# A change to a kernel

A Trainium2 kernel in Tile. Each change is traced through the code before it is run; then its result is given, and at the end why.

## The kernel

This version passes the check below.

~~~python
from contextlib import ExitStack
import concourse.bass as bass
import concourse.tile as tile
from concourse import mybir
from concourse.bass import ds, ts
from concourse.masks import make_identity
from concourse._compat import with_exitstack
F32 = mybir.dt.float32
BF16 = mybir.dt.bfloat16
I8 = mybir.dt.int8
I32 = mybir.dt.int32
AF = mybir.ActivationFunctionType
ALU = mybir.AluOpType
AX = mybir.AxisListType
P = 128
T = 512
LN_EPS = 1e-05
Q_EPS = 1e-06
ROUND = 12582912.0
DIAG_STATES = [1, 4, 9, 13]
PREP_AT = dict(
    stats=(-19, -17, -15, -13),
    aggregate=(-18, -16, -14, -12),
    rstd=-11,
    norm=(5, 6, 7, 8),
    xnt_pe=(10, 12, 14, 16),
    xnt_act=(11, 13, 15, 17),
    xp_pe=(18, 19, 20, 22),
    xp_act=23,
    bt_pe=24,
    bt_act=25,
    dt_pe=(27, 29, 31, 33),
    softplus=(28, 30, 32, 34),
    dlt_pe=(36, 38, 40, 42),
    du=(37, 39, 41, 43),
)
POST_AT = dict(
    load=(0, 6),
    residual=(8, 10, 12, 13),
    stats=(15, 18, 20, 22),
    aggregate=(16, 19, 21, 23),
    rstd=23,
    norm=(29, 31, 33, 34),
    amax=(33, 36),
    scales=37,
    inverses=41,
    add_bias=(39, 43),
    rnd=(46, 47, 48, 49),
    q_pe=(50, 53, 59, 65),
    q_act=(52, 55, 61, 67),
    o_pe=(56, 62, 68, 71),
    o_out=(58, 64, 70, 73),
    add_x1=(65, 74),
    store=(71, 80),
)
LATE_AT = dict(
    load=(0, 6),
    residual=(8, 10, 12, 13),
    stats=(15, 18, 20, 22),
    aggregate=(16, 19, 21, 23),
    rstd=23,
    norm=(25, 27, 29, 30),
    amax=(28, 31),
    scales=33,
    inverses=36,
    add_bias=(35, 39),
    rnd=(37, 38, 39, 40),
    q_pe=(38, 41, 47, 53),
    q_act=(40, 43, 49, 55),
    o_pe=(44, 50, 56, 59),
    o_out=(46, 52, 58, 61),
    add_x1=(53, 61),
    store=(60, 66),
)
SKIP_AT = (45, 47, 49, 51)
EXP_NONE = (28, 29, 30, 31, 32, 33, 34)
EXP_TWO = (23, 25, 35, 36, 37, 39, 41)
@with_exitstack
def kernel_body(
    ctx: ExitStack,
    tc: tile.TileContext,
    x: bass.AP,
    a_log: bass.AP,
    d_skip: bass.AP,
    xproj_t: bass.AP,
    dtproj_t: bass.AP,
    dt_b: bass.AP,
    wq_t: bass.AP,
    w_scale: bass.AP,
    bias: bass.AP,
    out: bass.AP,
):
    nc = tc.nc
    B, L, DM = x.shape
    N = a_log.shape[1]
    R = dtproj_t.shape[0]
    E = xproj_t.shape[1]
    OUT = w_scale.shape[0]
    ND = DM // P
    NT = T // P
    G = 4
    NG = N // G
    NPAIR = N // 2
    CPB = L // T
    NCHUNK = B * CPB
    assert OUT == T == DM
    xf = x.flatten_outer_dims().rearrange("(k c p) d -> k p c d", p=P, c=NT)
    of = out.flatten_outer_dims()
    const = ctx.enter_context(tc.tile_pool(name="const", bufs=1))
    xpool = ctx.enter_context(tc.tile_pool(name="xp", bufs=3))
    chan = ctx.enter_context(tc.tile_pool(name="chan", bufs=2))
    bcp = ctx.enter_context(tc.tile_pool(name="bc", bufs=3))
    work = ctx.enter_context(tc.tile_pool(name="work", bufs=2))
    small = ctx.enter_context(tc.tile_pool(name="small", bufs=6))
    dram = ctx.enter_context(tc.tile_pool(name="dram", bufs=2, space=bass.MemoryType.DRAM))
    diagd = ctx.enter_context(tc.tile_pool(name="diagd", bufs=1, space=bass.MemoryType.DRAM))
    ps_y = ctx.enter_context(tc.tile_pool(name="ps_y", bufs=1, space=bass.MemoryType.PSUM))
    ps_b = ctx.enter_context(tc.tile_pool(name="ps_b", bufs=3, space=bass.MemoryType.PSUM))
    ps_m = ctx.enter_context(tc.tile_pool(name="ps_m", bufs=1, space=bass.MemoryType.PSUM))
    pin = tc.keep_in_program_order
    xn = {}
    def load_x(k):
        t = xpool.tile([P, NT, DM], F32, tag="x", name=f"x_{k}")
        pin(nc.sync.dma_start(out=t, in_=xf[k]))
        xn[k] = t
    x_0 = xpool.tile([P, NT, DM], F32, tag="x", name="x_0")
    for i in range(NT):
        pin(nc.sync.dma_start(out=x_0[:, i, :], in_=xf[0][:, i, :]))
    xn[0] = x_0
    ident = const.tile([P, P], F32, name="ident")
    make_identity(nc, ident)
    alog_sb = const.tile([P, ND, N], F32, name="alog_sb")
    pin(nc.scalar.dma_start(out=alog_sb, in_=a_log.rearrange("(c p) n -> p c n", p=P)))
    xproj_sb = const.tile([P, ND, E], F32, name="xproj_sb")
    pin(nc.scalar.dma_start(out=xproj_sb, in_=xproj_t.rearrange("(c p) e -> p c e", p=P)))
    dtproj_sb = const.tile([P, DM], F32, name="dtproj_sb")
    pin(nc.gpsimd.memset(dtproj_sb, 0.0))
    pin(nc.scalar.dma_start(out=dtproj_sb[:R], in_=dtproj_t))
    xp = const.tile([P, T], F32, name="xp")
    pin(nc.gpsimd.memset(xp, 0.0))
    dtb_sb = const.tile([P, ND], F32, name="dtb_sb")
    pin(nc.scalar.dma_start(out=dtb_sb, in_=dt_b.rearrange("(c p) -> p c", p=P)))
    dsk_sb = const.tile([P, ND], F32, name="dsk_sb")
    pin(nc.scalar.dma_start(out=dsk_sb, in_=d_skip.rearrange("(c p) -> p c", p=P)))
    if NCHUNK > 1:
        load_x(1)
    wq_i32 = work.tile([P, ND, OUT // 4], I32, tag="hc", bufs=3, name="wq_i32")
    pin(nc.sync.dma_start(out=wq_i32, in_=wq_t.rearrange("(c p) o -> p c o", p=P)))
    nhalf = const.tile([P, NT], F32, name="nhalf")
    pin(nc.gpsimd.memset(nhalf, -0.5))
    zeros = work.tile([P, T], F32, tag="hc", bufs=3, name="zeros")
    pin(nc.vector.memset(zeros, 0.0))
    a_exp = const.tile([P, ND, N], F32, name="a_exp")
    pin(nc.scalar.activation(a_exp, alog_sb, AF.Exp))
    warm = small.tile([P, NT], F32, tag="warm", bufs=1, name="warm")
    pin(nc.scalar.activation(warm, nhalf, AF.Softplus))
    a_neg = const.tile([P, ND, N], F32, name="a_neg")
    diag_d = const.tile([P, ND, P], F32, name="diag_d")
    wq_sb = const.tile([P, ND, OUT], BF16, name="wq_sb")
    ws_b = const.tile([P, OUT], F32, name="ws_b")
    bias_b = const.tile([P, OUT], F32, name="bias_b")
    state = [const.tile([P, ND], F32, name=f"state_{n}") for n in range(N)]
    DIAG = DIAG_STATES
    dg_dram = [diagd.tile([len(DIAG), P, NT, P], F32, name=f"dg_{j}") for j in range(2)]
    def is_diag(k, n):
        return n in DIAG or (k == 0 and n == 0)
    def zero_diagonals(j):
        for i in range(len(DIAG)):
            pin(nc.sync.dma_start(out=dg_dram[j][i], in_=zeros.rearrange("p (i t) -> p i t", t=P)))
    def late_constants():
        pin(nc.vector.tensor_scalar(a_neg, a_exp, -1.0, None, ALU.mult))
    def gpsimd_constants():
        for d in range(ND):
            pin(
                nc.gpsimd.tensor_scalar(
                    diag_d[:, d, :], ident, dsk_sb[:, d : d + 1], None, ALU.mult
                )
            )
        pin(nc.gpsimd.tensor_copy(wq_sb, wq_i32.bitcast(I8)))
    SLOTS = N * ND
    xn_t, delta, b_t = {}, {}, {}
    cts, bcs = {}, {}
    sts = {}
    mvs, nmrs, rstds, x1, zs, qts = {}, {}, {}, {}, {}, {}
    das, pbs, bts, hs, hcs, ys = {}, {}, {}, {}, {}, {}
    def stats(key, i, n, src):
        if i == 0:
            mvs[key] = small.tile([P, n, 2], F32, tag=f"mv{n}", name=f"mv_{key}")
        st = small.tile([P, 6], F32, tag="st", name=f"st_{key}_{i}")
        pin(nc.vector.bn_stats(st, src))
        sts[key, i] = st
    def aggregate(key, i):
        pin(nc.vector.bn_aggr(mvs[key][:, i, :], sts.pop((key, i))))
    def rstd_of(key, n):
        ve = small.tile([P, n], F32, tag="ve", name=f"ve_{key}")
        pin(nc.gpsimd.tensor_scalar(ve, mvs[key][:, :, 1], LN_EPS, None, ALU.add))
        rstd = small.tile([P, n], F32, tag="rstd", name=f"rstd_{key}")
        pin(nc.gpsimd.tensor_tensor(rstd, ve, nhalf[:, :n], ALU.pow))
        nm = small.tile([P, n], F32, tag="nm", name=f"nm_{key}")
        pin(nc.gpsimd.tensor_scalar(nm, mvs.pop(key)[:, :, 0], -1.0, None, ALU.mult))
        nmr = small.tile([P, n], F32, tag="nmr", name=f"nmr_{key}")
        pin(nc.gpsimd.tensor_tensor(nmr, nm, rstd, ALU.mult))
        nmrs[key], rstds[key] = nmr, rstd
    def store_diagonals(k):
        dg = dg_dram[k % 2]
        for j, n in enumerate(DIAG):
            pin(
                nc.sync.dma_start(
                    out=bass.AP(
                        tensor=dg.tensor,
                        offset=dg.offset + j * P * NT * P,
                        ap=[[NT * P + 1, P], [P, NT]],
                    ),
                    in_=b_t[k][:, :, n],
                )
            )
    def misc(name):
        return ps_m.tile([P, T], F32, tag="ps", name=name)
    def prep(k):
        key = f"a{k}"
        st = {}
        def norm(i):
            pin(
                nc.scalar.activation(
                    xn[k][:, i, :],
                    xn[k][:, i, :],
                    AF.Identity,
                    bias=nmrs[key][:, i : i + 1],
                    scale=rstds[key][:, i : i + 1],
                )
            )
        def xnt_pe(d):
            pt = misc(f"pxn_{k}_{d}")
            for i in range(NT):
                pin(nc.tensor.transpose(pt[:, ts(i, P)], xn[k][:, i, ts(d, P)], ident))
            st["pt", d] = pt
        def xnt_act(d):
            if d == 0:
                xn_t[k] = chan.tile([P, ND, T], F32, tag="xnT", name=f"xnT_{k}")
            pin(nc.scalar.copy(xn_t[k][:, d, :], st.pop(("pt", d))))
        def xp_pe(d):
            if d == 0:
                st["pp"] = misc(f"pxp_{k}")
            pin(
                nc.tensor.matmul(
                    st["pp"][:E],
                    lhsT=xproj_sb[:, d, :],
                    rhs=xn_t[k][:, d, :],
                    start=(d == 0),
                    stop=(d == ND - 1),
                )
            )
        def xp_act():
            pin(nc.scalar.copy(xp[:E], st.pop("pp")[:E]))
            bc = dram.tile([N, T], F32, tag="bc", name=f"bc_{k}")
            pin(nc.sync.dma_start(out=bc, in_=xp[R + N : E]))
            bcs[k] = bc
        def bt_pe():
            pt = misc(f"pbt_{k}")
            for i in range(NT):
                pin(
                    nc.tensor.transpose(
                        pt[:, ds(i * E, E)], xp[:E, ts(i, P)], ident[:E, :E]
                    )
                )
            st["pbt"] = pt
        def bt_act():
            t = chan.tile([P, NT, N], F32, tag="BT", name=f"BT_{k}")
            pin(
                nc.scalar.copy(
                    t, st.pop("pbt")[:, : NT * E].rearrange("p (i e) -> p i e", e=E)[:, :, R : R + N]
                )
            )
            b_t[k] = t
            store_diagonals(k)
        def dt_pe(d):
            pd = misc(f"pdt_{k}_{d}")
            pin(
                nc.tensor.matmul(
                    pd, lhsT=dtproj_sb[:, ts(d, P)], rhs=xp, start=True, stop=True
                )
            )
            st["pd", d] = pd
        def softplus(d):
            if d == 0:
                delta[k] = chan.tile([P, ND, T], F32, tag="delta", name=f"delta_{k}")
            pin(
                nc.scalar.activation(
                    delta[k][:, d, :], st.pop(("pd", d)), AF.Softplus, bias=dtb_sb[:, d : d + 1]
                )
            )
        def dlt_pe(i):
            pt = misc(f"pdl_{k}_{i}")
            for d in range(ND):
                pin(nc.tensor.transpose(pt[:, ts(d, P)], delta[k][:, d, ts(i, P)], ident))
            st["pdl", i] = pt
        def du(i):
            t = xn[k][:, i, :]
            pin(nc.vector.tensor_tensor(t, st.pop(("pdl", i)), t, ALU.mult))
        at = PREP_AT
        each = dict(
            stats=lambda i: stats(key, i, NT, xn[k][:, i, :]),
            aggregate=lambda i: aggregate(key, i),
            norm=norm,
            xnt_pe=xnt_pe,
            xnt_act=xnt_act,
            xp_pe=xp_pe,
            dt_pe=dt_pe,
            softplus=softplus,
            dlt_pe=dlt_pe,
            du=du,
        )
        once = dict(rstd=lambda: rstd_of(key, NT), xp_act=xp_act, bt_pe=bt_pe, bt_act=bt_act)
        steps = []
        for name, step in each.items():
            for i, slot in enumerate(at[name]):
                steps.append((slot, lambda step=step, i=i: step(i)))
        for name, step in once.items():
            steps.append((at[name], step))
        return sorted(steps, key=lambda at: at[0])
    def prep_first(second):
        x = xn[0]
        mv = small.tile([P, NT, 2], F32, tag=f"mv{NT}", name="mv_0")
        ve = small.tile([P, NT], F32, tag="ve", name="ve_0")
        rstd = small.tile([P, NT], F32, tag="rstd", name="rstd_0")
        nmr = small.tile([P, NT], F32, tag="nmr", name="nmr_0")
        xnt = chan.tile([P, ND, T], F32, tag="xnT", name="xnT_0")
        xn_t[0] = xnt
        dl = chan.tile([P, ND, T], F32, tag="delta", name="delta_0")
        delta[0] = dl
        bt = chan.tile([P, NT, N], F32, tag="BT", name="BT_0")
        b_t[0] = bt
        pts, pps = {}, {}
        def measure(i):
            st = small.tile([P, 6], F32, tag="st", name=f"st_0_{i}")
            pin(nc.vector.bn_stats(st, x[:, i, :]))
            pin(nc.vector.bn_aggr(mv[:, i, :], st))
            one = slice(i, i + 1)
            pin(nc.vector.tensor_scalar(ve[:, one], mv[:, i, 1:2], LN_EPS, None, ALU.add))
            pin(nc.gpsimd.tensor_tensor(rstd[:, one], ve[:, one], nhalf[:, one], ALU.pow))
        def norm(i):
            one = slice(i, i + 1)
            pin(
                nc.vector.tensor_scalar(
                    nmr[:, one], mv[:, i, 0:1], -1.0, rstd[:, one], ALU.mult, ALU.mult
                )
            )
            pin(
                nc.scalar.activation(
                    x[:, i, :], x[:, i, :], AF.Identity, bias=nmr[:, one], scale=rstd[:, one]
                )
            )
        def turn(i):
            pt = ps_b.tile([P, T], F32, tag="b", name=f"pxn_0_{i}")
            for d in range(ND):
                pin(nc.tensor.transpose(pt[:, ts(d, P)], x[:, i, ts(d, P)], ident))
            pts[i] = pt
        def turned(i):
            pin(
                nc.scalar.copy(
                    xnt[:, :, ts(i, P)], pts.pop(i).rearrange("p (d t) -> p d t", t=P)
                )
            )
        def project(i):
            pp = misc(f"pxp_0_{i}")
            for d in range(ND):
                pin(
                    nc.tensor.matmul(
                        pp[:E, :P],
                        lhsT=xproj_sb[:, d, :],
                        rhs=xnt[:, d, ts(i, P)],
                        start=(d == 0),
                        stop=(d == ND - 1),
                    )
                )
            pin(nc.vector.tensor_copy(xp[:E, ts(i, P)], pp[:E, :P]))
        def dt(i):
            for d in range(ND):
                if i == 0:
                    pps[d] = ps_y.tile([P, T], F32, tag=f"y{d}", name=f"pdt_0_{d}")
                pin(
                    nc.tensor.matmul(
                        pps[d][:, ts(i, P)],
                        lhsT=dtproj_sb[:, ts(d, P)],
                        rhs=xp[:, ts(i, P)],
                        start=True,
                        stop=True,
                    )
                )
        pw = misc("pwarm")
        for _ in range(9):
            pin(nc.tensor.matmul(pw[:, :P], lhsT=ident, rhs=ident, start=True, stop=True))
        measure(0)
        measure(1)
        norm(0)
        turn(0)
        measure(2)
        norm(1)
        turn(1)
        turned(0)
        measure(3)
        norm(2)
        turn(2)
        turned(1)
        late_constants()
        norm(3)
        project(0)
        turn(3)
        turned(2)
        turned(3)
        project(1)
        dt(0)
        project(2)
        dt(1)
        project(3)
        dt(2)
        bc = dram.tile([N, T], F32, tag="bc", name="bc_0")
        pin(nc.sync.dma_start(out=bc, in_=xp[R + N : E]))
        bcs[0] = bc
        for step in second[:4]:
            step()
        dt(3)
        pbt = ps_b.tile([P, T], F32, tag="b", name="pbt_0")
        for i in range(NT):
            pin(nc.tensor.transpose(pbt[:, ds(i * E, E)], xp[:E, ts(i, P)], ident[:E, :E]))
        pin(
            nc.vector.tensor_copy(
                bt, pbt[:, : NT * E].rearrange("p (i e) -> p i e", e=E)[:, :, R : R + N]
            )
        )
        load_c(0)
        for s in range(2):
            bts[s] = work.tile([P, NT, P], F32, tag="dg", bufs=2, name=f"dg_0_{s}")
            for i in range(NT):
                pin(
                    nc.gpsimd.tensor_scalar(
                        bts[s][:, i, :], ident, bt[:, i, s : s + 1], None, ALU.mult
                    )
                )
        for d in range(ND):
            pin(
                nc.scalar.activation(
                    dl[:, d, :], pps[d], AF.Softplus, bias=dtb_sb[:, d : d + 1]
                )
            )
            pt = ps_b.tile([P, T], F32, tag="b", name=f"pdl_0_{d}")
            for i in range(NT):
                pin(nc.tensor.transpose(pt[:, ts(i, P)], dl[:, d, ts(i, P)], ident))
            t = x[:, :, ts(d, P)]
            pin(nc.vector.tensor_tensor(t, pt.rearrange("p (i d) -> p i d", d=P), t, ALU.mult))
            if d in (1, 2):
                b_pe(d - 1)
        for step in second[4:]:
            step()
        gpsimd_constants()
        zero_diagonals(0)
        store_diagonals(0)
        pin(nc.sync.dma_start(out=ws_b, in_=w_scale.partition_broadcast(P)))
        pin(nc.sync.dma_start(out=bias_b, in_=bias.partition_broadcast(P)))
        zero_diagonals(1)
    def post(k):
        key = f"f{k}"
        st = {}
        def load(j):
            t = work.tile([P, 2, DM], F32, tag="x1", bufs=3, name=f"x1_{k}_{j}")
            pin(nc.sync.dma_start(out=t, in_=xf[k][:, ds(2 * j, 2), :]))
            x1[k, j] = t
        def x1_of(i):
            return x1[k, i // 2][:, i % 2, :]
        def residual(i):
            pin(nc.vector.tensor_tensor(x1_of(i), ys.pop((k, i)), x1_of(i), ALU.add))
        def norm(i):
            if i == 0:
                zs[k] = work.tile([P, NT, DM], F32, tag="z", bufs=1, name=f"z_{k}")
            pin(
                nc.scalar.activation(
                    zs[k][:, i, :],
                    x1_of(i),
                    AF.Identity,
                    bias=nmrs[key][:, i : i + 1],
                    scale=rstds[key][:, i : i + 1],
                )
            )
        def add_bias(j):
            t = x1[k, j]
            b = bias_b.unsqueeze(1).to_broadcast([P, 2, OUT])
            pin(nc.gpsimd.tensor_tensor(t, t, b, ALU.add))
        def amax(j):
            if j == 0:
                st["am"] = small.tile([P, NT], F32, tag="am", name=f"am_{k}")
            two = slice(2 * j, 2 * j + 2)
            pin(
                nc.vector.tensor_reduce(
                    st["am"][:, two], zs[k][:, two, :], AX.X, ALU.max, apply_absolute_value=True
                )
            )
        def scales():
            xs = small.tile([P, NT], F32, tag="xs", name=f"xs_{k}")
            pin(nc.gpsimd.tensor_scalar(xs, st["am"], Q_EPS, 1.0 / 127.0, ALU.max, ALU.mult))
            st["xs"] = xs
        def inverses():
            rs = small.tile([P, NT], F32, tag="rs", name=f"rs_{k}")
            pin(nc.vector.reciprocal(rs, st["xs"]))
            st["rs"] = rs
        def rnd(i):
            z = zs[k][:, i, :]
            pin(nc.scalar.activation(z, z, AF.Copy, bias=ROUND, scale=st["rs"][:, i : i + 1]))
        def q_pe(i):
            pz = misc(f"pz_{k}_{i}")
            for d in range(ND):
                pin(nc.tensor.transpose(pz[:, ts(d, P)], zs[k][:, i, ts(d, P)], ident))
            st["pz", i] = pz
        def q_act(i):
            qt = work.tile([P, ND, P], BF16, tag="qT", name=f"qT_{k}_{i}")
            pin(
                nc.scalar.activation(
                    qt, st.pop(("pz", i)).rearrange("p (d t) -> p d t", t=P), AF.Copy, bias=-ROUND
                )
            )
            qts[i] = qt
        def o_pe(i):
            po = misc(f"po_{k}_{i}")
            qt = qts.pop(i)
            for d in range(ND):
                pin(
                    nc.tensor.matmul(
                        po, lhsT=qt[:, d, :], rhs=wq_sb[:, d, :], start=(d == 0), stop=(d == ND - 1)
                    )
                )
            st["po", i] = po
        def o_out(i):
            pin(
                nc.vector.scalar_tensor_tensor(
                    zs[k][:, i, :],
                    st.pop(("po", i)),
                    st["xs"][:, i : i + 1],
                    ws_b,
                    ALU.mult,
                    ALU.mult,
                )
            )
        def add_x1(j):
            o = zs[k][:, ds(2 * j, 2), :]
            pin(nc.gpsimd.tensor_tensor(o, o, x1.pop((k, j)), ALU.add))
        def store(j):
            pin(
                nc.sync.dma_start(
                    out=of[ds(k * T + 2 * j * P, 2 * P), :].rearrange("(c p) d -> p c d", p=P),
                    in_=zs[k][:, ds(2 * j, 2), :],
                )
            )
        at = POST_AT if k < NCHUNK - 2 else LATE_AT
        each = dict(
            residual=residual,
            stats=lambda i: stats(key, i, NT, x1_of(i)),
            aggregate=lambda i: aggregate(key, i),
            norm=norm,
            rnd=rnd,
            q_pe=q_pe,
            q_act=q_act,
            o_pe=o_pe,
            o_out=o_out,
        )
        pair = dict(load=load, amax=amax, add_bias=add_bias, add_x1=add_x1, store=store)
        once = dict(rstd=lambda: rstd_of(key, NT), scales=scales, inverses=inverses)
        steps = []
        for name, step in (each | pair).items():
            for i, slot in enumerate(at[name]):
                steps.append((slot, lambda step=step, i=i: step(i)))
        for name, step in once.items():
            steps.append((at[name], step))
        return sorted(steps, key=lambda at: at[0])
    LAST = NCHUNK * N
    def exp_unit(u):
        s, d = divmod(u, ND)
        if s >= LAST:
            return
        k, n = divmod(s, N)
        t = work.tile([P, T], F32, tag="da", bufs=10, name=f"da_{k}_{n}_{d}")
        pin(nc.scalar.activation(t, delta[k][:, d, :], AF.Exp, scale=a_neg[:, d, n : n + 1]))
        das[u] = t
    def bt_piece(s, i):
        if s >= LAST:
            return
        k, n = divmod(s, N)
        if is_diag(k, n):
            if i == 0:
                bts[s] = work.tile([P, NT, P], F32, tag="dg", bufs=2, name=f"dg_{k}_{n}")
                pin(nc.sync.dma_start(out=bts[s], in_=dg_dram[k % 2][DIAG.index(n)]))
            return
        if i == 0:
            bts[s] = work.tile([P, NT, DM], F32, tag="bT", bufs=3, name=f"bT_{k}_{n}")
        pin(
            nc.scalar.activation(
                bts[s][:, i, :], xn[k][:, i, :], AF.Copy, scale=b_t[k][:, i, n : n + 1]
            )
        )
    def b_pe(u):
        s, d = divmod(u, ND)
        if s >= LAST:
            return
        k, n = divmod(s, N)
        pb = ps_b.tile([P, T], F32, tag="b", name=f"pb_{k}_{n}_{d}")
        for i in range(NT):
            if is_diag(k, n):
                pin(
                    nc.tensor.matmul(
                        pb[:, ts(i, P)],
                        lhsT=xn[k][:, i, ts(d, P)],
                        rhs=bts[s][:, i, :],
                        start=True,
                        stop=True,
                    )
                )
            else:
                pin(nc.tensor.transpose(pb[:, ts(i, P)], bts[s][:, i, ts(d, P)], ident))
        pbs[u] = pb
    def scan(u):
        s, d = divmod(u, ND)
        k, n = divmod(s, N)
        if d == 0:
            hs[s] = work.tile([P, ND, T], F32, tag="h", bufs=3, name=f"h_{k}_{n}")
        pin(
            nc.vector.tensor_tensor_scan(
                hs[s][:, d, :],
                das.pop(u),
                pbs.pop(u),
                0.0 if k % CPB == 0 else state[n][:, d : d + 1],
                ALU.mult,
                ALU.add,
            )
        )
    def load_c(s):
        if s >= LAST:
            return
        k, n = divmod(s, N)
        t = bcp.tile([P, 2, T], F32, tag="c", name=f"c_{k}_{n}")
        pin(nc.sync.dma_start(out=t, in_=bcs[k][ds(n, 2), :].partition_broadcast(P)))
        cts[s // 2] = t
    def c_mult(s):
        if s < 0 or s >= LAST - 1:
            return
        k, n = divmod(s, N)
        h = hs.pop(s)
        if k % CPB != CPB - 1:
            pin(nc.gpsimd.tensor_copy(state[n], h[:, :, T - 1]))
        hc = work.tile([P, ND, T], F32, tag="hc", bufs=3, name=f"hc_{k}_{n}")
        c = cts[s // 2][:, n % 2, :]
        pin(nc.gpsimd.tensor_tensor(hc, h, c.unsqueeze(1).to_broadcast([P, ND, T]), ALU.mult))
        hcs[s] = hc
    def y_pe(s, i):
        if s < 0 or s >= LAST - 1:
            return
        k, n = divmod(s, N)
        if n == 0:
            y = ps_y.tile([P, DM], F32, tag=f"y{i}", name=f"y_{k}_{i}")
            ys[k, i] = y
        y = ys[k, i]
        for d in range(ND):
            pin(
                nc.tensor.matmul(
                    y[:, ts(d, P)],
                    lhsT=hcs[s][:, d, ts(i, P)],
                    rhs=ident,
                    is_transpose=True,
                    start=(n == 0 and d == 0),
                    stop=(n == N - 1 and d == ND - 1),
                    skip_group_check=True,
                )
            )
    def skip_pe(k, i):
        for d in range(ND):
            pin(
                nc.tensor.matmul(
                    ys[k, i][:, ts(d, P)],
                    lhsT=xn_t[k][:, d, ts(i, P)],
                    rhs=diag_d[:, d, :],
                    start=False,
                    stop=False,
                    skip_group_check=True,
                )
            )
    def finish():
        k, s = NCHUNK - 1, LAST - 1
        h = hs.pop(s)
        hc = work.tile([P, ND, T], F32, tag="hc", bufs=3, name=f"hc_{k}_{N - 1}")
        c = cts[s // 2][:, (N - 1) % 2, :]
        for d in range(ND):
            pin(nc.vector.tensor_tensor(hc[:, d, :], h[:, d, :], c, ALU.mult))
            for i in range(NT):
                pin(
                    nc.tensor.matmul(
                        ys[k, i][:, ts(d, P)],
                        lhsT=hc[:, d, ts(i, P)],
                        rhs=ident,
                        is_transpose=True,
                        start=False,
                        stop=(d == ND - 1),
                        skip_group_check=True,
                    )
                )
        mv = small.tile([P, NT, 2], F32, tag=f"mv{NT}", name="mv_last")
        am = small.tile([P, NT], F32, tag="am", name="am_last")
        xs = small.tile([P, NT], F32, tag="xs", name="xs_last")
        rs = small.tile([P, NT], F32, tag="rs", name="rs_last")
        ve = small.tile([P, NT], F32, tag="ve", name="ve_last")
        rstd = small.tile([P, NT], F32, tag="rstd", name="rstd_last")
        nmr = small.tile([P, NT], F32, tag="nmr", name="nmr_last")
        z_all = work.tile([P, NT, DM], F32, tag="z", bufs=1, name="z_last")
        def x1_of(i):
            return x1[k, i // 2][:, i % 2, :]
        def measure(i):
            one = slice(i, i + 1)
            t = x1_of(i)
            pin(nc.vector.tensor_tensor(t, ys.pop((k, i)), t, ALU.add))
            st = small.tile([P, 6], F32, tag="st", name=f"st_last_{i}")
            pin(nc.vector.bn_stats(st, t))
            pin(nc.vector.bn_aggr(mv[:, i, :], st))
            pin(nc.vector.tensor_scalar(ve[:, one], mv[:, i, 1:2], LN_EPS, None, ALU.add))
            pin(nc.gpsimd.tensor_tensor(rstd[:, one], ve[:, one], nhalf[:, one], ALU.pow))
        def norm(i):
            one = slice(i, i + 1)
            pin(
                nc.vector.tensor_scalar(
                    nmr[:, one], mv[:, i, 0:1], -1.0, rstd[:, one], ALU.mult, ALU.mult
                )
            )
            pin(
                nc.scalar.activation(
                    z_all[:, i, :], x1_of(i), AF.Identity, bias=nmr[:, one], scale=rstd[:, one]
                )
            )
        def quantise(i):
            one = slice(i, i + 1)
            z = z_all[:, i, :]
            pin(
                nc.vector.tensor_reduce(
                    am[:, one], z, AX.X, ALU.max, apply_absolute_value=True
                )
            )
            pin(
                nc.vector.tensor_scalar(
                    xs[:, one], am[:, one], Q_EPS, 1.0 / 127.0, ALU.max, ALU.mult
                )
            )
            pin(nc.vector.reciprocal(rs[:, one], xs[:, one]))
            pin(nc.scalar.activation(z, z, AF.Copy, bias=ROUND, scale=rs[:, one]))
            pin(nc.gpsimd.tensor_tensor(x1_of(i), x1_of(i), bias_b, ALU.add))
            pz = ps_b.tile([P, T], F32, tag="b", name=f"pz_last_{i}")
            for d in range(ND):
                pin(nc.tensor.transpose(pz[:, ts(d, P)], z[:, ts(d, P)], ident))
            qt = work.tile([P, ND, P], BF16, tag="qT", name=f"qT_last_{i}")
            pin(
                nc.scalar.activation(
                    qt, pz.rearrange("p (d t) -> p d t", t=P), AF.Copy, bias=-ROUND
                )
            )
            po = ps_y.tile([P, T], F32, tag=f"y{i}", name=f"po_last_{i}")
            for d in range(ND):
                pin(
                    nc.tensor.matmul(
                        po, lhsT=qt[:, d, :], rhs=wq_sb[:, d, :], start=(d == 0), stop=(d == ND - 1)
                    )
                )
            return po
        def output(i, po):
            o = z_all[:, i, :]
            pin(
                nc.vector.scalar_tensor_tensor(
                    o, po, xs[:, i : i + 1], ws_b, ALU.mult, ALU.mult
                )
            )
            adder = nc.vector if i == NT - 1 else nc.gpsimd
            pin(adder.tensor_tensor(o, o, x1_of(i), ALU.add))
            pin(nc.sync.dma_start(out=of[ds(k * T + i * P, P), :], in_=o))
        pos = {}
        measure(0)
        measure(1)
        norm(0)
        measure(2)
        norm(1)
        pos[0] = quantise(0)
        measure(3)
        norm(2)
        pos[1] = quantise(1)
        norm(3)
        pos[2] = quantise(2)
        output(0, pos[0])
        pos[3] = quantise(3)
        for i in range(1, NT):
            output(i, pos[i])
    todo = [[] for _ in range((NCHUNK + 2) * SLOTS)]
    def plan(first, steps):
        for slot, step in steps:
            todo[first + slot].append(step)
    prep_of = [prep(k) for k in range(NCHUNK)]
    prep_first([step for slot, step in prep_of[1] if slot < 0] if NCHUNK > 1 else [])
    ahead = 7
    for u in range(ahead):
        exp_unit(u)
    for k in range(NCHUNK):
        plan(k * SLOTS, [(SKIP_AT[i], lambda k=k, i=i: skip_pe(k, i)) for i in range(NT)])
        if k < NCHUNK - 1:
            plan((k + 1) * SLOTS, post(k))
        if k + 1 < NCHUNK:
            plan(k * SLOTS, [at for at in prep_of[k + 1] if at[0] >= 0 or k > 0])
    for u in range(NCHUNK * SLOTS + 11):
        k, slot = divmod(u, SLOTS)
        s, d = divmod(u, ND)
        if d == 0:
            c_mult(s - 1)
            if s % 2 == 0:
                load_c(s + 2)
        for _ in range(0 if slot in EXP_NONE else 2 if slot in EXP_TWO else 1):
            exp_unit(ahead)
            ahead += 1
        if k < NCHUNK:
            bt_piece(s + 2, d)
            b_pe(u + 2)
            scan(u)
        y_pe(*divmod(u - 11, ND))
        for step in todo[u]:
            step()
        if slot == 2 and k + 2 < NCHUNK:
            load_x(k + 2)
        if k == NCHUNK - 1 and slot in (55, 62):
            j = (55, 62).index(slot)
            t = work.tile([P, 2, DM], F32, tag="x1", bufs=3, name=f"x1_{k}_{j}")
            pin(nc.sync.dma_start(out=t, in_=xf[k][:, ds(2 * j, 2), :]))
            x1[k, j] = t
    finish()
_OUT = "out_0_dram"
def kernel(
    L0_attn_x,
    L0_attn_A_log,
    L0_attn_D,
    L0_attn_x_proj_w,
    L0_attn_dt_proj_w,
    L0_attn_dt_proj_b,
    L0_ffn_weight_q,
    L0_ffn_weight_scale,
    L0_ffn_bias,
):
    import numpy as _np
    import concourse.bacc as _bacc
    from concourse.bass_utils import run_bass_kernel_spmd as _run
    given = {
        "x": _np.asarray(L0_attn_x),
        "a_log": _np.asarray(L0_attn_A_log),
        "d_skip": _np.asarray(L0_attn_D),
        "xproj_t": _np.asarray(L0_attn_x_proj_w).T,
        "dtproj_t": _np.asarray(L0_attn_dt_proj_w).T,
        "dt_b": _np.asarray(L0_attn_dt_proj_b),
        "wq_t": _np.ascontiguousarray(_np.asarray(L0_ffn_weight_q).T).view(_np.int32),
        "w_scale": _np.asarray(L0_ffn_weight_scale),
        "bias": _np.asarray(L0_ffn_bias),
    }
    nc = _bacc.Bacc("TRN2", target_bir_lowering=False, num_devices=1)
    arrays, args = {}, []
    for name, a in given.items():
        a = _np.ascontiguousarray(a)
        arrays[f"in_{name}_dram"] = a
        args.append(
            nc.dram_tensor(
                f"in_{name}_dram", a.shape, mybir.dt.from_np(a.dtype), kind="ExternalInput"
            ).ap()
        )
    shape = given["x"].shape
    args.append(nc.dram_tensor(_OUT, shape, F32, kind="ExternalOutput").ap())
    with tile.TileContext(nc) as tc:
        kernel_body(tc, *args)
    r = _run(nc, [arrays], core_ids=[0])
    return r.results[0][_OUT]
~~~

## The check

Each version is built for the chip and then run in the instruction-level simulator with its race detector on. The run must end, and the outputs must be finite and agree with the reference within bounds. A version can fail by a data race, a semaphore race, a deadlock, NaN or inf, wrong values, a read of memory that it has not written, or a refusal by the build. The simulator fills memory that was never written with NaN and refuses most reads of bytes that still belong to an earlier tile. Tile gives a tile its slot at its first write; tiles of one tag take their slots in the order in which the code first writes them, while other ready work may be reordered; a deadlock over slots is found when the kernel is built.

## Change 1, to the kernel above

~~~diff
--- before.py
+++ after.py
@@ -13,6 +13,7 @@
 ALU = mybir.AluOpType
 AX = mybir.AxisListType
 P = 128
+HALF = 64
 T = 512
 LN_EPS = 1e-05
 Q_EPS = 1e-06
@@ -36,7 +37,7 @@
 )
 POST_AT = dict(
     load=(0, 6),
-    residual=(8, 10, 12, 13),
+    residual=(9, 10, 12, 13),
     stats=(15, 18, 20, 22),
     aggregate=(16, 19, 21, 23),
     rstd=23,
@@ -55,7 +56,7 @@
 )
 LATE_AT = dict(
     load=(0, 6),
-    residual=(8, 10, 12, 13),
+    residual=(9, 10, 12, 13),
     stats=(15, 18, 20, 22),
     aggregate=(16, 19, 21, 23),
     rstd=23,
@@ -377,7 +378,9 @@
         def dt(i):
             for d in range(ND):
                 if i == 0:
-                    pps[d] = ps_y.tile([P, T], F32, tag=f"y{d}", name=f"pdt_0_{d}")
+                    if d % 2 == 0:
+                        pdt = ps_y.tile([P, 2, T], F32, tag=f"y{d // 2}", name=f"pdt_0_{d // 2}")
+                    pps[d] = pdt[:, d % 2, :]
                 pin(
                     nc.tensor.matmul(
                         pps[d][:, ts(i, P)],
@@ -458,6 +461,8 @@
         pin(nc.sync.dma_start(out=ws_b, in_=w_scale.partition_broadcast(P)))
         pin(nc.sync.dma_start(out=bias_b, in_=bias.partition_broadcast(P)))
         zero_diagonals(1)
+    def split(t):
+        return t.rearrange("p (d h c) -> p d h c", h=2, c=HALF)
     def post(k):
         key = f"f{k}"
         st = {}
@@ -468,7 +473,8 @@
         def x1_of(i):
             return x1[k, i // 2][:, i % 2, :]
         def residual(i):
-            pin(nc.vector.tensor_tensor(x1_of(i), ys.pop((k, i)), x1_of(i), ALU.add))
+            t = split(x1_of(i))
+            pin(nc.vector.tensor_tensor(t, y_of(k, i), t, ALU.add))
         def norm(i):
             if i == 0:
                 zs[k] = work.tile([P, NT, DM], F32, tag="z", bufs=1, name=f"z_{k}")
@@ -652,34 +658,42 @@
         if s < 0 or s >= LAST - 1:
             return
         k, n = divmod(s, N)
-        if n == 0:
-            y = ps_y.tile([P, DM], F32, tag=f"y{i}", name=f"y_{k}_{i}")
-            ys[k, i] = y
-        y = ys[k, i]
+        if n == 0 and i % 2 == 0:
+            ys[k, i // 2] = ps_y.tile(
+                [P, 2, 2, ND, HALF], F32, tag=f"y{i // 2}", name=f"y_{k}_{i // 2}"
+            )
         for d in range(ND):
+            y_halves(k, i, d, hcs[s], first=(n == 0 and i % 2 == 0 and d == 0))
+    def y_halves(k, i, d, hc, first=False, last=False):
+        for half in range(2):
+            rows = ds(half * HALF, HALF)
             pin(
                 nc.tensor.matmul(
-                    y[:, ts(d, P)],
-                    lhsT=hcs[s][:, d, ts(i, P)],
-                    rhs=ident,
+                    ys[k, i // 2][:, half, i % 2, d, :],
+                    lhsT=hc[rows, d, ts(i, P)],
+                    rhs=ident[rows, rows],
                     is_transpose=True,
-                    start=(n == 0 and d == 0),
-                    stop=(n == N - 1 and d == ND - 1),
+                    start=first,
+                    stop=last,
                     skip_group_check=True,
                 )
             )
+    def y_of(k, i):
+        return ys[k, i // 2][:, :, i % 2, :, :].rearrange("p h d c -> p d h c")
     def skip_pe(k, i):
         for d in range(ND):
-            pin(
-                nc.tensor.matmul(
-                    ys[k, i][:, ts(d, P)],
-                    lhsT=xn_t[k][:, d, ts(i, P)],
-                    rhs=diag_d[:, d, :],
-                    start=False,
-                    stop=False,
-                    skip_group_check=True,
-                )
-            )
+            for half in range(2):
+                rows = ds(half * HALF, HALF)
+                pin(
+                    nc.tensor.matmul(
+                        ys[k, i // 2][:, half, i % 2, d, :],
+                        lhsT=xn_t[k][rows, d, ts(i, P)],
+                        rhs=diag_d[rows, d, rows],
+                        start=False,
+                        stop=False,
+                        skip_group_check=True,
+                    )
+                )
     def finish():
         k, s = NCHUNK - 1, LAST - 1
         h = hs.pop(s)
@@ -688,17 +702,7 @@
         for d in range(ND):
             pin(nc.vector.tensor_tensor(hc[:, d, :], h[:, d, :], c, ALU.mult))
             for i in range(NT):
-                pin(
-                    nc.tensor.matmul(
-                        ys[k, i][:, ts(d, P)],
-                        lhsT=hc[:, d, ts(i, P)],
-                        rhs=ident,
-                        is_transpose=True,
-                        start=False,
-                        stop=(d == ND - 1),
-                        skip_group_check=True,
-                    )
-                )
+                y_halves(k, i, d, hc, last=(d == ND - 1))
         mv = small.tile([P, NT, 2], F32, tag=f"mv{NT}", name="mv_last")
         am = small.tile([P, NT], F32, tag="am", name="am_last")
         xs = small.tile([P, NT], F32, tag="xs", name="xs_last")
@@ -707,15 +711,16 @@
         rstd = small.tile([P, NT], F32, tag="rstd", name="rstd_last")
         nmr = small.tile([P, NT], F32, tag="nmr", name="nmr_last")
         z_all = work.tile([P, NT, DM], F32, tag="z", bufs=1, name="z_last")
+        st = {}
         def x1_of(i):
             return x1[k, i // 2][:, i % 2, :]
         def measure(i):
             one = slice(i, i + 1)
             t = x1_of(i)
-            pin(nc.vector.tensor_tensor(t, ys.pop((k, i)), t, ALU.add))
-            st = small.tile([P, 6], F32, tag="st", name=f"st_last_{i}")
-            pin(nc.vector.bn_stats(st, t))
-            pin(nc.vector.bn_aggr(mv[:, i, :], st))
+            pin(nc.vector.tensor_tensor(split(t), y_of(k, i), split(t), ALU.add))
+            six = small.tile([P, 6], F32, tag="st", name=f"st_last_{i}")
+            pin(nc.vector.bn_stats(six, t))
+            pin(nc.vector.bn_aggr(mv[:, i, :], six))
             pin(nc.vector.tensor_scalar(ve[:, one], mv[:, i, 1:2], LN_EPS, None, ALU.add))
             pin(nc.gpsimd.tensor_tensor(rstd[:, one], ve[:, one], nhalf[:, one], ALU.pow))
         def norm(i):
@@ -755,7 +760,9 @@
                     qt, pz.rearrange("p (d t) -> p d t", t=P), AF.Copy, bias=-ROUND
                 )
             )
-            po = ps_y.tile([P, T], F32, tag=f"y{i}", name=f"po_last_{i}")
+            if i % 2 == 0:
+                st["po"] = ps_y.tile([P, 2, T], F32, tag=f"y{i // 2}", name=f"po_last_{i // 2}")
+            po = st["po"][:, i % 2, :]
             for d in range(ND):
                 pin(
                     nc.tensor.matmul(
~~~

### Trace

1. Hunks in order.
   - `HALF = 64` is a new constant.
   - `POST_AT` and `LATE_AT`: `residual` slot 0 moves from 8 to 9.
   - `prep_first.dt`: two `[P, 2, T]` tiles on tags y0 and y1 replace four `[P, T]` tiles on y0..y3.
   - `split`: a view of 512 columns as (d, h, c) = (4, 2, 64).
   - `residual`: reads `y_of(k, i)` and no longer pops.
   - `y_pe`, `y_halves`, `y_of`: accumulators of shape `[P, 2, 2, ND, HALF]`, two matmuls of 64 rows for each old one, new start and stop flags.
   - `skip_pe`: the same split.
   - `finish`: `y_halves`, a `st` dict, `six`, paired `po` tiles.

2. PSUM space. The new tile has 2·2·4·64 = 1024 fp32 values, 4096 bytes, two banks. With `bufs=1`, tags y0 and y1 take 4 banks. `[P, 2, T]` is also 4096 bytes, so the `pdt` and `po` tiles fit the same slots. `ps_b` takes 3 and `ps_m` takes 1. The total is 8 of 8, as before.

3. Where a matmul lands. Index order is (half, i%2, d, c). Half 0 covers fp32 elements 0..511, the first bank; half 1 covers 512..1023, the second. For half=1, i=3, d=3 the offset is 512+256+192 = 960, ending at 1024. No output crosses a bank.

4. Can two row tiles meet in one bank? Rows 0..63 always go to the half 0 bank and rows 64..127 to the half 1 bank, in `y_halves` and in `skip_pe`. The Trainium skill's PSUM page says different row tiles writing one bank × quadrant at once collide; here they never share a bank. The 128-row writers of these slots, `dt` and `po`, belong to other tiles, with a reader and a slot release in between.

5. Values. `lhsT=hc[rows, d, ts(i, P)]` is [64, 128], `ident[rows, rows]` is a 64×64 identity block, and the output is [128, 64]. Entry (t, c) is channel d·128 + half·64 + c at token i·128 + t. Both operands start at partition 0 or both at 64. `diag_d[rows, d, rows]` is the matching diagonal block; the omitted blocks are zero. `y_of` gives (d, h, c) with steps 64, 512, 1, and `split` gives 128, 64, 1, so channels line up.

6. Start flags: can one half of a pair lose its sum? `first` is true at n=0, i even, d=0, once for each half. It clears the bits of that bank only. The i=1 write comes at the next unit without start, finds clear bits and overwrites, and later n add. An odd i with start would have erased i=0; `i % 2 == 0` prevents that. Skip matmuls at slots 45..51 come around n=8, with bits set by then. The y matmuls of `finish` use no start. The fp32 transpose sets the bits, as measured on the PSUM page.

7. Stop flags. For all chunks but the last no y matmul now sets `stop`. On hardware `last_mm` has no effect, and a synchronised mid-group read is allowed. Every y matmul carries `skip_group_check=True`. In the last chunk `finish` sets stop at d=3 on both halves before the `po` matmuls take over the banks.

8. `residual` legality. The PSUM input is [128, 4, 2, 64]: three free dims, which the `tensor_tensor` layout's three 3-D patterns hold if partitions are counted apart, as the SBUF page describes operands. Only one input is in PSUM. One instruction reads two banks; the advanced page permits it.

9. Is residual ordered after both i of the pair? The last y_pe of chunk k, n=15, falls at next-chunk slots 7, 8, 9, 10 for i=0..3, ahead of `todo` in the loop. Residual 0 and 1 at 9 and 10 follow slot 8; 2 and 3 at 12 and 13 follow slot 10. Tile also serializes two engines on a bank of one tensor, so no PE write meets the read.

10. Slot reuse. Chunk k+1 first writes y0 at slot 11, after residual 1 at slot 10. It first writes y1 at slot 13 (13−11 = 2). In the loop `y_pe(*divmod(u - 11, ND))` precedes `for step in todo[u]`, so this write stands in code before residual(3), also at 13. Formerly y2 followed residual(2) at 12 and y3, at 14, followed residual(3). So the new y1 tile asks for its slot before the old tile's last reader is coded.

11. Does that inversion deadlock? PE stops at y_pe(k+1, n=0, i=2) until residual(3) has run on VectorE. Residual(3) needs y i=3 (PE, slot 10), the x1 load of slot 6, and earlier VectorE work. Scan 13 precedes it and needs `pb` 13, issued by `b_pe` at slot 11; the slot 13 `b_pe(u + 2)` needs only scan 12. The x1 load waits for `add_x1` of slot 65, next-chunk slot 1, whose inputs PE has long issued. None needs a PE instruction behind the blocked one, so no cycle exists while order is kept per engine. If `keep_in_program_order` bound all engines in one chain, there would be one. Its body is not printed; separate instruction streams favour the per-engine reading, and other ready work may be scheduled past a tile waiting for its slot.

12. `prep_first.dt`: `pdt` is created at d=0 and d=2 and read at d=1 and d=3 in the same i=0 call; later i uses only `pps`. Each 128-column write starts and stops alone. Clearing bits leaves earlier columns' data. Softplus reads all four before the first y write at slot 11.

13. `finish`: `po_last_0` is first written in quantise(0), after measure(0) and measure(1); `po_last_1` in quantise(2), after measure(3). The two `po` of a pair occupy separate banks, so one's `start=True` spares the other. `st` exists before `quantise`, and `six` removes the name clash in `measure`.

14. Keys and names. `ys[k, i // 2]` is created at even i before odd i uses it. Entries are no longer popped, but k keeps chunks apart. `y_of` is defined in `kernel_body` before any step runs.

15. Weighing. Banks, flags, indices and operand shapes close. The riskiest new access is the y1 write at slot 13 ahead of residual(3); the residual's own inputs, none of which needs a PE instruction behind that write, close it under per-engine ordering. A remaining doubt is a builder rule on 64-row fp32 transposes at partition 64, which the Trainium skill does not forbid. The forecast is a pass, with a slot deadlock as the main alternative.

Verdict before the run: it passes the check (chance of passing: 70 in 100).

### Result

The version passed the check. It also gave the right result on a Trainium2 chip.

## Why change 1 passed

A near version failed with a data race:

~~~text
PsumBankConflict: PSUM bank conflict (core 0): PE WRITE(y_0_0_477) and the earlier PE WRITE(y_0_0_477) both use PSUM bank 0, partitions 0-31, and nothing orders them: the earlier instruction is PE instruction #158 and engine PE is only synchronized with PE instructions through #141. PSUM collision: two Tensor Engine matmuls from different row tiles (stationary operands at SBUF partitions 64 and 0, tiling mode 64x128) write the same PSUM bank quadrant (partitions 0-127 and 0-127) without ordering. The PE array runs different row tiles of one tiling mode concurrently; on trn2 this is NRT error 1004 (PSUM_COLLISION) at 4 or more fp32 columns per matmul and silently wrong sums at 1-2 columns.
[cut]
~~~

From that version to this one (the hunks that bear on the fault; 11 others are left out):

~~~diff
--- before.py
+++ after.py
@@ -598,14 +602,11 @@
             )
         )
-    def b_pe(u, between=lambda: None):
+    def b_pe(u):
         s, d = divmod(u, ND)
         if s >= LAST:
-            between()
             return
         k, n = divmod(s, N)
         pb = ps_b.tile([P, T], F32, tag="b", name=f"pb_{k}_{n}_{d}")
         for i in range(NT):
-            if i == 1:
-                between()
             if is_diag(k, n):
                 pin(
@@ -654,39 +655,44 @@
         pin(nc.gpsimd.tensor_tensor(hc, h, c.unsqueeze(1).to_broadcast([P, ND, T]), ALU.mult))
         hcs[s] = hc
-    def y_pe(v):
-        pairs = []
-        for half, at in ((0, v), (1, v - 3)):
-            s, i = divmod(at, ND)
-            if 0 <= s < LAST - 1:
-                pairs.append((s, i, half))
+    def y_pe(s, i):
+        if s < 0 or s >= LAST - 1:
+            return
+        k, n = divmod(s, N)
+        if n == 0 and i % 2 == 0:
+            ys[k, i // 2] = ps_y.tile(
+                [P, 2, 2, ND, HALF], F32, tag=f"y{i // 2}", name=f"y_{k}_{i // 2}"
+            )
         for d in range(ND):
-            for s, i, half in pairs:
-                k, n = divmod(s, N)
-                if n == 0 and d == 0 and half == 0:
-                    ys[k, i] = ps_y.tile([P, DM], F32, tag=f"y{i}", name=f"y_{k}_{i}")
+            y_halves(k, i, d, hcs[s], first=(n == 0 and i % 2 == 0 and d == 0))
+    def y_halves(k, i, d, hc, first=False, last=False):
+        for half in range(2):
+            rows = ds(half * HALF, HALF)
+            pin(
+                nc.tensor.matmul(
+                    ys[k, i // 2][:, half, i % 2, d, :],
+                    lhsT=hc[rows, d, ts(i, P)],
+                    rhs=ident[rows, rows],
+                    is_transpose=True,
+                    start=first,
+                    stop=last,
+                    skip_group_check=True,
+                )
+            )
+    def y_of(k, i):
+        return ys[k, i // 2][:, :, i % 2, :, :].rearrange("p h d c -> p d h c")
+    def skip_pe(k, i):
+        for d in range(ND):
+            for half in range(2):
                 rows = ds(half * HALF, HALF)
                 pin(
                     nc.tensor.matmul(
-                        ys[k, i][:, ds(d * P + half * HALF, HALF)],
-                        lhsT=hcs[s][rows, d, ts(i, P)],
-                        rhs=ident[rows, rows],
-                        is_transpose=True,
-                        start=(n == 0 and d == 0 and half == 0),
-                        stop=(n == N - 1 and d == ND - 1 and half == 1),
+                        ys[k, i // 2][:, half, i % 2, d, :],
+                        lhsT=xn_t[k][rows, d, ts(i, P)],
+                        rhs=diag_d[rows, d, rows],
+                        start=False,
+                        stop=False,
                         skip_group_check=True,
                     )
                 )
-    def skip_pe(k, i):
-        for d in range(ND):
-            pin(
-                nc.tensor.matmul(
-                    ys[k, i][:, ts(d, P)],
-                    lhsT=xn_t[k][:, d, ts(i, P)],
-                    rhs=diag_d[:, d, :],
-                    start=False,
-                    stop=False,
-                    skip_group_check=True,
-                )
-            )
     def finish():
         k, s = NCHUNK - 1, LAST - 1
@@ -825,8 +824,7 @@
         if k < NCHUNK:
             bt_piece(s + 2, d)
-            b_pe(u + 2, lambda: y_pe(u - Y_BEHIND))
+            b_pe(u + 2)
             scan(u)
-        else:
-            y_pe(u - Y_BEHIND)
+        y_pe(*divmod(u - 11, ND))
         for step in todo[u]:
             step()
~~~

The easiest place to break was the PE array itself. The change splits each 128-row matmul into the y accumulators (in `y_pe`, `skip_pe` and `finish`) into two with `rows = ds(half * HALF, HALF)`, so stationary operands start at SBUF partition 0 or 64: two row tiles. The PSUM page and the message give the same rule: different row tiles of one tiling mode writing one bank × quadrant at the same time collide, and program order on PE does not prevent it.

The line that keeps it right is the output index `ys[k, i // 2][:, half, i % 2, d, :]` over `[P, 2, 2, ND, HALF]`. Half 0 fills fp32 elements 0 to 511 and half 1 fills 512 to 1023, so each row tile has its own bank. `skip_pe` and `finish` use the same index.

The near version wrote `ys[k, i][:, ds(d * P + half * HALF, HALF)]` into a one-bank `[P, DM]` tile, so both halves shared the bank. Its `((0, v), (1, v - 3))` kept the two halves of one call on different tiles. But half 1 of one call and half 0 of the next use the same i: the calls with v=3 and v=4 both write `y_0_0`. The message reports bank 0 of `y_0_0`, operands at partitions 64 and 0. That these two calls are the named pair is likely, not printed. The near version on a chip: not run.

The trace in hindsight. The forecast was right. Step 4 decided it: each half keeps to its own bank, in `y_halves` and in `skip_pe`. Recounted: 4096 bytes per tile, 4 + 3 + 1 = 8 banks, offset 960 ending at 1024, and the y1 write at slot 13 coded before residual(3). The result settles three doubts: the slot request of step 11 does not deadlock, the three-free-dim operand of step 8 builds, and the 64-row transposes at partition 64 are accepted and give right values on the chip. Step 11 rested partly on a guess about `keep_in_program_order`, whose body is not printed; step 8 was conditional on how dimensions are counted. Steps 9 and 11 also use 16 states, a shape not printed.

To carry over. When a full-height matmul is split into row tiles, check for every pair of calls, not only within one call, that outputs of different row tiles fall in different PSUM banks or quadrants, or are ordered by a wait or an explicit drain.
